# Hand-over of the scaled queries from ScalarE through PSUM to VectorE in the last image's closing phase

A Trainium2 kernel in raw Bass, reviewed for correctness before it was run.

## The reference

~~~python
import numpy as np
import jax
import jax.numpy as jnp
def _softmax(x, axis=-1):
    return jax.nn.softmax(x, axis=axis)
def _gelu(x):
    return jax.nn.gelu(x, approximate=True)
def _silu(x):
    return jax.nn.silu(x)
def _sigmoid(x):
    return jax.nn.sigmoid(x)
def _layernorm(x, axis=-1, eps=1e-5):
    m = jnp.mean(x, axis=axis, keepdims=True)
    v = jnp.var(x, axis=axis, keepdims=True)
    return (x - m) / jnp.sqrt(v + eps)
def _scatter_add(tgt, idx, src, axis=0):
    return tgt.at[idx].add(src)
def _segment_sum(src, seg, n):
    return jax.ops.segment_sum(src, seg, n)
kernel_name = 'mk_conv_preact_d1_conv_nchw256_ec19a6'
def setup_inputs(seed: int = 0):
    np.random.seed(seed)
    _w = jnp.asarray
    def _rec_inputs():
        import jax
        import jax.numpy as jnp
        _gk = jax.random.key(seed)
        x = -0.0002422 + 1 * jax.random.normal(jax.random.fold_in(_gk, 1), (16, 256, 80, 80), jnp.float32)
        return x
    x = _rec_inputs()
    def _L0_conv_setup():
        import jax, jax.numpy as jnp
        import numpy as np
        NUM_HEADS = 8
        key = jax.random.key(seed)
        ks = jax.random.split(key, 6)
        B, C, H, W = (16, 256, 80, 80)
        N = H * W
        x = jax.random.normal(ks[0], (B, C, H, W), dtype=jnp.float32)
        qkv_w = jax.random.normal(ks[1], (3 * C, C), dtype=jnp.float32) * C ** (-0.5)
        qkv_b = jax.random.normal(ks[2], (3 * C,), dtype=jnp.float32) * 0.02
        pos_enc = jax.random.normal(ks[3], (1, N, C), dtype=jnp.float32) * 0.02
        proj_w = jax.random.normal(ks[4], (C, C), dtype=jnp.float32) * C ** (-0.5)
        proj_b = jax.random.normal(ks[5], (C,), dtype=jnp.float32) * 0.02
        return {'x': x, 'qkv_w': qkv_w, 'qkv_b': qkv_b, 'pos_enc': pos_enc, 'proj_w': proj_w, 'proj_b': proj_b}
    _L0_conv_all = _L0_conv_setup()
    _L0_conv_in = {k: v for k, v in _L0_conv_all.items() if k in ('qkv_w', 'qkv_b', 'pos_enc', 'proj_w', 'proj_b', )}
    del _L0_conv_all
    return {
        "x": x,
        "L0_conv_qkv_w": _L0_conv_in["qkv_w"],
        "L0_conv_qkv_b": _L0_conv_in["qkv_b"],
        "L0_conv_pos_enc": _L0_conv_in["pos_enc"],
        "L0_conv_proj_w": _L0_conv_in["proj_w"],
        "L0_conv_proj_b": _L0_conv_in["proj_b"],
    }
def reference(x, L0_conv_qkv_w, L0_conv_qkv_b, L0_conv_pos_enc, L0_conv_proj_w, L0_conv_proj_b):
    import jax
    import jax.numpy as jnp
    def _L0_conv_ref(x, qkv_w, qkv_b, pos_enc, proj_w, proj_b):
        import jax, jax.numpy as jnp
        import numpy as np
        NUM_HEADS = 8
        b1, c1, h1, w1 = x.shape
        h = NUM_HEADS
        xt = x.reshape(b1, c1, -1).transpose(0, 2, 1)
        B, N, C = xt.shape
        qkv = xt @ qkv_w.T + qkv_b
        q, k, v = jnp.split(qkv, 3, axis=-1)
        k = k + pos_enc[:, :N, :]
        q = jax.nn.relu(q)
        k = jax.nn.relu(k)
        def to_heads(t):
            return t.reshape(B, N, h, C // h).transpose(0, 2, 1, 3).reshape(B * h, N, C // h)
        q, k, v = map(to_heads, (q, k, v))
        i, j = (q.shape[-2], k.shape[-2])
        c, d = (k.shape[-1], v.shape[-1])
        q = q.astype(jnp.float32)
        k = k.astype(jnp.float32)
        v = v.astype(jnp.float32)
        z = 1.0 / (jnp.einsum('bic,bc->bi', q, k.sum(axis=1)) + 1e-06)
        if i * j * (c + d) > c * d * (i + j):
            kv = jnp.einsum('bjc,bjd->bcd', k, v)
            out = jnp.einsum('bic,bcd,bi->bid', q, kv, z)
        else:
            qk = jnp.einsum('bic,bjc->bij', q, k)
            out = jnp.einsum('bij,bjd,bi->bid', qk, v, z)
        out = out.reshape(B, h, N, C // h).transpose(0, 2, 1, 3).reshape(B, N, C)
        out = out @ proj_w.T + proj_b
        return out.transpose(0, 2, 1).reshape(b1, c1, h1, w1)
    def _gn(v, G=32, eps=1e-5):
        B_, C_, H_, W_ = v.shape
        g = v.reshape(B_, G, C_ // G, H_, W_)
        m = jnp.mean(g, axis=(2, 3, 4), keepdims=True)
        s = jnp.var(g, axis=(2, 3, 4), keepdims=True)
        return ((g - m) / jnp.sqrt(s + eps)).reshape(v.shape)
    def _ln_c(v, eps=1e-6):
        m = jnp.mean(v, axis=1, keepdims=True)
        s = jnp.var(v, axis=1, keepdims=True)
        return (v - m) / jnp.sqrt(s + eps)
    def _ln_t(v, eps=1e-5):
        m = jnp.mean(v, axis=-1, keepdims=True)
        s = jnp.var(v, axis=-1, keepdims=True)
        return (v - m) / jnp.sqrt(s + eps)
    def _to_tokens(v):
        B_, C_, H_, W_ = v.shape
        return v.reshape(B_, C_, H_ * W_).transpose(0, 2, 1)
    def _from_tokens(t, like):
        B_, C_, H_, W_ = like.shape
        return t.transpose(0, 2, 1).reshape(B_, C_, H_, W_)
    x = x + _L0_conv_ref(_gn(x), L0_conv_qkv_w, L0_conv_qkv_b, L0_conv_pos_enc, L0_conv_proj_w, L0_conv_proj_b)
    return x
_drawn_inputs = setup_inputs
def setup_inputs(seed=0):
    import zlib
    import numpy as np
    out = dict(_drawn_inputs(seed))
    spreads = {}
    factors = {'L0_conv_pos_enc': 8.0, 'L0_conv_proj_b': 2.705}
    for name, (base, spread) in spreads.items():
        noise = np.random.default_rng([zlib.crc32(name.encode()), seed]).standard_normal(out[name].shape)
        drawn = base * np.exp(spread * noise) if base else spread * noise
        out[name] = jnp.asarray(drawn.astype(out[name].dtype))
    for name, factor in factors.items():
        out[name] = (out[name] * factor).astype(out[name].dtype)
    return out
~~~

## The kernel before

This version failed with a data race:

~~~text
RaceCondition: Single-core race (core 0)
WRITE(psK) without proper synchronization with prior op READ(psK) which is Activation instruction #2516, but this WRITE is only synchronized with Activation instructions through #2514.
Prior Instruction I-35605 : ACT Activation wait:S[z_stored1]>=240 out=[dt.float32@zt_set+512:[[1024, 128], [1, 512]]] in=[dt.float32@psK_set+512:[[1024, 128], [1, 512]], dt.float32@consts_set+1:[[2, 128], [1, 1]], 1, 0] func=ActivationFunctionType.Identity  update:S[zt_ready]++1
Current Instruction I-35607 : ACT Activation wait:S[u_ready]>=196 out=[dt.float32@psK_set:[[1024, 128], [1, 1024]]] in=[dt.float32@q_set+11264:[[13312, 128], [1, 1024]], 0, 1, 0] func=ActivationFunctionType.Copy 
~~~

Parts that the change does not touch are left out, as marked.

~~~python
from contextlib import ExitStack
import numpy as np
import concourse.bass as bass
from concourse import mybir
B, C, H, W = 16, 256, 80, 80
N = H * W
HEADS = 8
HD = C // HEADS
P = 128
CC = C // P
GROUP = C // 32
BLK = 512
HALF = BLK // 2
TILES = HALF // P
NBLK = 1 + N // BLK
LAST = NBLK - 1
NHB = N // HALF
HPC = P // HD
GRP1 = 16
QSLOTS = 13
WIN = 12
GN_EPS = 1e-5
Z_EPS = 1e-6
def build(nc, x, wqk_d, wv_d, pw_d, bq_d, bk_d, bv_d, pb_d, pos, ident_d, gavg_d, hmask_d, bmask_d, esel_d, posb_d, y):
    F32 = mybir.dt.float32
    F32R = mybir.dt.float32r
    ALU = mybir.AluOpType
    ACT = mybir.ActivationFunctionType
    AX = mybir.AxisListType
    ctx = ExitStack()
    with ctx:
        def sb(name, shape, dt=F32):
            return ctx.enter_context(nc.sbuf_tensor(name, shape, dt))
        def ps(name, shape):
            return ctx.enter_context(nc.psum_tensor(name, shape, F32))
        def sem(name):
            return ctx.enter_context(nc.semaphore(name))
# ... lines 38 to 83 left out
        psT = ps("psT", [P, BLK])
        psK = ps("psK", [P, 2, BLK])
        psX = ps("psX", [P, 3, BLK])
        zd = nc.dram_tensor("z_rows", (2, P, BLK), F32, kind="Internal").ap()
# ... lines 88 to 138 left out
        den_done = sem("den_done")
        zt_ready = sem("zt_ready")
        z_stored = [sem(f"z_stored{i}") for i in range(2)]
        zb_landed = [sem(f"zb_landed{i}") for i in range(2)]
        up_ready = sem("up_ready")
        rc_ready = sem("rc_ready")
        u_ready = sem("u_ready")
# ... lines 146 to 152 left out
        bk_b = mt
        def size(t):
            return HALF if t == LAST else BLK
        def tokens(t):
            return bass.ds(t * BLK, size(t))
        def x_part(b, t):
            return x[b, :, :, tokens(t)].rearrange("c p n -> p c n")
# ... lines 160 to 179 left out
        def hl_of(t):
            return tail_or(hl_tail[:], hl, t, 4)
        def q_of(n, t):
            return q_tail[:, n % 2] if t == LAST else q[:, ((NBLK - 1) * n + t) % QSLOTS]
        def q_gone(n, t):
            return (n - 2, LAST) if t == LAST else divmod((NBLK - 1) * n + t - QSLOTS, NBLK - 1)
        def xn_of(n, t):
            return xn[:, (NBLK * n + t) % 2, :, 0:size(t)]
        def par(n, h):
            return (NHB * n + h) % 2
        def zb_of(n, t):
            return zb[:, (NBLK * n + t) % 2, :, 0:size(t)]
        def half_no(n, h):
            return NHB * n + h + 1
# ... lines 194 to 244 left out
        def _(sp):
# ... lines 246 to 295 left out
            def load_zb(n, t):
                wait(sp, u_ready, blk_no(n, t) - 2)
                sp.wait_ge(z_stored[t // 8], 16 * (n + 1))
                k = size(t)
                r = 32 * (t % 4) + 8 * (t % 8 // 4)
                rows = zd[t // 8, r:r + 8, 0:k].rearrange("(c h) n -> h c n", c=CC)
# ... lines 302 to 353 left out
            for t in range(NBLK):
                if t >= 4:
                    sp.wait_ge(x_first[t % 4], 16 * (t // 4))
                sp.dma_start(q_of(0, t), x_part(0, t)).then_inc(x_first[t % 4], 16)
                if t == 3:
                    sp.dma_start(gavg[:], gavg_d).then_inc(g_loaded, 16)
# ... lines 360 to 402 left out
        def _(pe):
# ... lines 404 to 413 left out
            def transpose_and_k(n, h):
# ... lines 415 to 424 left out
                for i in range(TILES):
                    s = tok + i * P
                    terms = [(c, a, w) for c in range(CC) for a, w in ((0, 0), (0, 1), (1, 0))]
                    for j, (c, a, w) in enumerate(terms):
                        last = mm(psK[:, par(n, h), i * C:(i + 1) * C], hl_of(t)[:, a, c, s:s + P], wqk[:, w, c, C:2 * C],
                                  start=(j == 0), stop=(j == len(terms) - 1))
                last.then_inc(k_done, 1)
# ... lines 432 to 444 left out
            def query(n, t, m, bank):
                k = size(t)
                terms = [(c, a, w) for c in range(CC) for w, a in ((0, 0), (0, 1), (1, 0))]
                for j, (c, a, w) in enumerate(terms):
# ... lines 449 to 451 left out
            def denominators(n, g, bank):
# ... lines 453 to 455 left out
                for s in range(2):
                    for c in range(CC):
                        w = WIN - 8 * s - 4 * c
                        for j in range(4):
                            t = 8 * g + 4 * s + j
                            if t in blocks:
                                k = size(t)
                                final = t + 4 not in blocks and c == CC - 1
                                last = mm(bank[32 * j:32 * j + 32, 0:k], swin[:, c, w:w + 32], q_of(n, t)[:, c, :],
                                          start=(s == 0 and c == 0), stop=final)
                last.then_inc(den_done, 1)
            def output(n, t, u, banks, bank_free):
                k = size(t)
                pe.wait_ge(ul_ready, blk_no(n, t))
                if t == 0:
# ... lines 471 to 499 left out
            def query_a(n, t):
                qn, qt = q_at(n, t)
                wait(pe, q_saved, two_no(qn, qt, 0) - CC)
                if n > 0 and n < B and t in (1, 3):
                    pe.wait_ge(zt_ready, 2 * (n - 1) + (1 if t == 1 else 2))
                query(qn, qt, 0, 2)
            def query_b(n, t):
# ... lines 507 to 576 left out
            def finish(n):
# ... lines 578 to 581 left out
                out_step(n, 0, uhl)
                denominators(n - 1, 0, psK[:, 0])
                query_b(n, 0)
                kv_product(n - 1, psT)
# ... lines 586 to 588 left out
                query_b(n, 1)
                denominators(n - 1, 1, psK[:, 1])
                def tail_free(m):
                    if m == 0:
# ... lines 593 to 611 left out
        def _(dve):
# ... lines 613 to 659 left out
            def key_add(n, h):
# ... lines 661 to 666 left out
                dve.wait_ge(k_done, half_no(n, h))
                v.tensor_tensor(psK[:, par(n, h), :], psK[:, par(n, h), :], posb[:, s, :], ALU.add).then_inc(kt_ready, 1)
            def key_low(n, h):
                hp = par(n, h)
                dve.wait_ge(kh_ready, half_no(n, h))
                v.scalar_tensor_tensor(out=kk[:, hp, :, 1, :], in0=psK[:, hp, :].rearrange("p (i n) -> p i n", i=TILES),
                                       scalar=0.0, in1=kk[:, hp, :, 0, :].bitcast(F32),
                                       op0=ALU.max, op1=ALU.subtract).then_inc(kl_ready, 1)
            def residual(n, t, banks):
                k = size(t)
                if n == B - 1:
                    dve.wait_ge(x_last[last_slot(t)], last_no(t))
# ... lines 679 to 709 left out
                dve.wait_ge(mh_ready, n + 1)
                v.tensor_tensor(mhl[:, 1, :, :], mt[:], mhl[:, 0, :, :], ALU.subtract).then_inc(ml_ready, 1)
            def invert(n, g, parts=(0, 1)):
                dve.wait_ge(zt_ready, 2 * n + g + 1)
                for i in parts:
                    v.reciprocal(zt[:, g, i * HALF:(i + 1) * HALF], zt[:, g, i * HALF:(i + 1) * HALF]).then_inc(rc_ready, 1)
            def step(n, t):
                junction = not first(n)
                if t == 1 and junction:
                    kv_masked(n - 1, psX[:, 1])
                x_low_t(n, 2 * t)
                key_add(n, 2 * t)
                if t == 1 and junction:
                    invert(n - 1, 0)
                if t == 2 and junction:
                    m_total(n - 1, psX[:, 1])
                for sn, s in stats_at(n, t):
                    block_stats(sn, s)
                key_low(n, 2 * t)
                if t == 0 and junction:
                    g_total(n - 1)
                if has_out(n, t):
                    on, ot = out_of(n, t)
                    residual(on, ot, psX[:, 0:2])
                if t in (3, 4) and junction:
                    invert(n - 1, 1, (t - 3,))
                if t < LAST:
                    x_low_t(n, 2 * t + 1)
                    key_add(n, 2 * t + 1)
                    if t == 0 and junction:
                        key_scale(n - 1, psX[:, 1])
                    if t == 2 and junction:
                        m_low(n - 1)
                    key_low(n, 2 * t + 1)
                if n + 1 < B:
                    if t == 8:
                        gn_channels(n + 1)
                    if t == 9:
                        gn_offsets(n + 1)
                    if t == 10:
                        gn_variance(n + 1)
                    if t == 11:
                        gn_rstd(n + 1)
                if first(n):
                    late_setup(t)
            def late_setup(t):
                if t == 2:
                    dve.wait_ge(late_loaded, 16 * 6)
                if t == 5:
                    for c in range(CC):
                        last = v.tensor_scalar(bvm[:, c, :], bmask, bv[:, c:c + 1], None, ALU.mult)
                    last.then_inc(bvm_ready, 1)
                if t == 7:
                    dve.wait_ge(bpb_done, 1)
                    v.tensor_copy(bpb[:].rearrange("p c n -> p (c n)"), psX[:, 1, :]).then_inc(setup_done, 1)
            def batch(n):
                for t in range(NBLK):
                    step(n, t)
            def u_low(n, t, u):
                dve.wait_ge(up_ready, t + 1)
                v.tensor_tensor(u[:, 1, :, 0:size(t)], psK[:, :, 0:size(t)], u[:, 0, :, 0:size(t)],
                                ALU.subtract).then_inc(ul_ready, 1)
            def finish(n):
                u = [hl[:, 1], hl[:, 2], uhl]
                key_scale(n - 1, psT)
                g_total(n - 1)
                residual(n - 2, LAST - 2, psX[:, 0:2])
                invert(n - 1, 0)
                kv_masked(n - 1, psT)
                residual(n - 2, LAST - 1, psX[:, 0:2])
                m_total(n - 1, psT)
                m_low(n - 1)
                invert(n - 1, 1)
                residual(n - 2, LAST, psX[:, 0:2])
                u_low(n - 1, 0, u[0])
                u_low(n - 1, 1, u[1])
                for t in range(NBLK):
                    residual(n - 1, t, psG if t % 2 else psX[:, 0:2])
                    if t + 2 < NBLK:
                        u_low(n - 1, t + 2, u[(t + 2) % 3])
            v.memset(ones, 1.0)
            v.memset(zeps, Z_EPS)
            v.memset(kvm[:], 0.0)
            v.memset(swin[:], 0.0)
            def first_x(t):
                dve.wait_ge(x_first[t % 4], 16 * (t // 4 + 1))
                for c in range(CC):
                    last = v.bn_stats(stats[:, c, t, :], q_of(0, t)[:, c, :])
                last.then_inc(first_stats, 1)
            for t in range(NBLK):
                first_x(t)
            gn_channels(0)
            gn_offsets(0)
            gn_variance(0)
            gn_rstd(0)
            for n in range(B):
                batch(n)
            finish(B)
        @block.scalar
        def _(act):
            a = nc.scalar.activation
            def gn_root(n):
                act.wait_ge(gn_step, 10 * n + 5)
                a(gtmp[:], gvar[:], ACT.Sqrt).then_inc(gn_sqrt, 1)
            def normalise(n, t):
                src = q_of(0, t) if first(n) else xa_of(t)
                if not first(n):
                    act.wait_ge(xa_landed[slot2(t)], landed2(n - 1, t))
                act.wait_ge(gn_ready, n + 1)
                used = NHB * n + (2 * t - 2 if t else -1)
                wait(act, t_done, used)
                wait(act, xl_ready, used)
                for c in range(CC):
                    last = a(xn_of(n, t)[:, c, :], src[:, c, :], ACT.Identity,
                             bias=nbias[:, c:c + 1], scale=rstd[:, c:c + 1])
                last.then_inc(xn_ready, 1)
            def xn_high(n, t):
                if t == LAST:
                    wait(act, q_done, two_no(n - 1, LAST, 1))
                elif t >= 4:
                    act.wait_ge(q_done, two_no(n, t - 4, 1))
                else:
                    wait(act, q_done, two_no(n - 1, t + 8, 1))
                act.wait_ge(xn_ready, blk_no(n, t))
                a(hl_of(t)[:, 0, :, :], xn_of(n, t), ACT.Copy).then_inc(xh_ready, 1)
            def x_high_t(n, h):
                act.wait_ge(t_done, half_no(n, h))
                wait(act, g_done, half_no(n, h) - 2)
                a(xt[:, par(n, h), 0, :, :].rearrange("p i n -> p (i n)"), psT[:], ACT.Copy).then_inc(xth_ready, 1)
            def key_high(n, h):
                wait(act, g_done, half_no(n, h) - 2)
                act.wait_ge(kt_ready, half_no(n, h))
                a(kk[:, par(n, h), :, 0, :], psK[:, par(n, h), :].rearrange("p (i n) -> p i n", i=TILES),
                  ACT.Relu).then_inc(kh_ready, 1)
            def key_keep(n, h):
                wait(act, ks_done, half_no(n, h) - 2)
                act.wait_ge(kl_ready, half_no(n, h))
                a(kt[:, par(n, h), :], psK[:, par(n, h), :], ACT.Relu).then_inc(kr_ready, 1)
            def save_q(n, t, m, bank):
                if m == 0:
                    wait(act, ul_ready, blk_no(*q_gone(n, t)))
                act.wait_ge(q_done, two_no(n, t, m))
                a(q_of(n, t)[:, m, :], psX[:, bank, 0:size(t)], ACT.Relu, bias=bq[:, m:m + 1]).then_inc(q_saved, 1)
            def u_high(n, t, u, used):
                act.wait_ge(u_ready, blk_no(n, t))
                wait(act, o_done, used)
                a(u[:, 0, :, 0:size(t)], q_of(n, t), ACT.Copy).then_inc(uh_ready, 1)
            def u_step(n, t):
                un, ut = u_of(n, t)
                u_high(un, ut, uhl, two_no(un, ut, 1) - CC)
            def g_copy(n):
                act.wait_ge(g_done, NHB * (n + 1))
                wait(act, ml_ready, n)
                if first(n):
                    act.wait_ge(pos_added, NHB)
                a(mt[:], psG[:, :, C:2 * C], ACT.Copy).then_inc(gl_copied, 1)
            def z_plus(n, g, bank):
                act.wait_ge(den_done, 2 * n + g + 1)
                wait(act, z_stored[g], 16 * n)
                a(zt[:, g, :], bank, ACT.Identity, bias=zeps).then_inc(zt_ready, 1)
            def m_high(n):
                act.wait_ge(m_sum, n + 1)
                wait(act, o_done, CC * NBLK * n)
                a(mhl[:, 0, :, :], mt[:], ACT.Copy).then_inc(mh_ready, 1)
            def step(n, t):
                if t in (1, 3) and not first(n):
                    z_plus(n - 1, t // 2, psX[:, 2])
                x_high_t(n, 2 * t)
                if t == 0 and not first(n):
                    g_copy(n - 1)
                key_high(n, 2 * t)
                if has_q(n, t):
                    save_q(*q_at(n, t), 0, 2)
                key_keep(n, 2 * t)
                nxt = (n, t + 1) if t < LAST else (n + 1, 0)
                if nxt[0] < B:
                    normalise(*nxt)
                    xn_high(*nxt)
                if t == 2 and not first(n):
                    m_high(n - 1)
                if t < LAST:
                    x_high_t(n, 2 * t + 1)
                if has_u(n, t):
                    u_step(n, t)
                if t < LAST:
                    key_high(n, 2 * t + 1)
                    key_keep(n, 2 * t + 1)
                if has_q(n, t):
                    save_q(*q_at(n, t), 1, 0)
                if t == 10 and n + 1 < B:
                    gn_root(n + 1)
            def batch(n):
                for t in range(NBLK):
                    step(n, t)
            def finish(n):
                u = [hl[:, 1], hl[:, 2], uhl]
                def u_last(t):
                    act.wait_ge(u_ready, blk_no(n - 1, t))
                    if t > 0:
                        act.wait_ge(ul_ready, blk_no(n - 1, t - 1))
                    a(psK[:, :, 0:size(t)], q_of(n - 1, t), ACT.Copy)
                    u_high(n - 1, t, u[t % 3], two_no(n - 1, t - 3, 1) if t >= 2 else 0)
                save_q(*q_at(n, 0), 0, 2)
                g_copy(n - 1)
                u_step(n, 0)
                z_plus(n - 1, 0, psK[:, 0])
                save_q(*q_at(n, 0), 1, 0)
                save_q(*q_at(n, 1), 0, 2)
                u_step(n, 1)
                save_q(*q_at(n, 1), 1, 0)
                m_high(n - 1)
                z_plus(n - 1, 1, psK[:, 1])
                for t in range(NBLK):
                    u_last(t)
            act.wait_ge(w_loaded, 16 * 5)
            a(wqk[:, 0, :, :], wqk_raw, ACT.Copy).then_inc(w_high, 1)
            gn_root(0)
            normalise(0, 0)
            xn_high(0, 0)
            for n in range(B):
                batch(n)
            finish(B)
        @block.gpsimd
        def _(pool):
            g = nc.gpsimd
            def xn_low(n, t):
                pool.wait_ge(xh_ready, blk_no(n, t))
                for h in halves(t):
                    s = slice(h % 2 * HALF, h % 2 * HALF + HALF)
                    g.tensor_tensor(hl_of(t)[:, 1, :, s], xn_of(n, t)[:, :, s], hl_of(t)[:, 0, :, s],
                                    ALU.subtract).then_inc(xl_ready, 1)
            def key_sum(n, h):
                if h == 0:
                    return
                both = kacc[:].rearrange("p i n -> p (i n)")
                pool.wait_ge(kr_ready, half_no(n, h))
                if h == 1:
                    wait(pool, ksum_done, n)
                    g.tensor_tensor(both, kt[:, 0, :], kt[:, 1, :], ALU.add).then_inc(ks_done, 2)
                else:
                    wait(pool, ks_done, half_no(n, h) - 1)
                    g.tensor_tensor(both, both, kt[:, par(n, h), :], ALU.add).then_inc(ks_done, 1)
            def scale(n, t):
                pool.wait_ge(zb_landed[(NBLK * n + t) % 2], zb_no(n, t))
                g.tensor_tensor(q_of(n, t), q_of(n, t), zb_of(n, t), ALU.mult).then_inc(u_ready, 1)
            def u_low(n, t, u):
                pool.wait_ge(uh_ready, blk_no(n, t))
                g.tensor_tensor(u[:, 1, :, 0:size(t)], q_of(n, t), u[:, 0, :, 0:size(t)], ALU.subtract).then_inc(ul_ready, 1)
            def step(n, t):
                if has_u(n, t):
                    scale(*u_of(n, t))
                key_sum(n, 2 * t)
                if t < LAST:
                    xn_low(n, t + 1)
                elif n + 1 < B:
                    xn_low(n + 1, 0)
                if has_u(n, t):
                    u_low(*u_of(n, t), uhl)
                if t < LAST:
                    key_sum(n, 2 * t + 1)
            def batch(n):
                for t in range(NBLK):
                    step(n, t)
            pool.wait_ge(w_high, 1)
            g.tensor_tensor(wqk[:, 1, :, :], wqk_raw, wqk[:, 0, :, :], ALU.subtract).then_inc(w_low, 1)
            xn_low(0, 0)
            for n in range(B):
                batch(n)
            for t in (LAST - 1, LAST):
                scale(B - 2, t)
                u_low(B - 2, t, uhl)
            for t in range(NBLK):
                scale(B - 1, t)
def kernel(**inputs):
    import concourse.bacc as bacc
    from concourse.bass_utils import run_bass_kernel_spmd
    x = np.ascontiguousarray(inputs["x"])
    qkv_w = np.asarray(inputs["L0_conv_qkv_w"])
    qkv_b = np.asarray(inputs["L0_conv_qkv_b"])
    proj_w = np.asarray(inputs["L0_conv_proj_w"])
    proj_b = np.asarray(inputs["L0_conv_proj_b"])
    chan = np.arange(P)
    same_head = (chan[:, None] // HD == chan[None, :] // HD)
    row = 32 * np.arange(CC)[None, :, None] + 4 * np.arange(GRP1)[:, None, None] + (chan // HD)[None, None, :]
    esel = (np.arange(P)[:, None, None, None] % 64 == row[None]).reshape(P, GRP1 * CC, P)
    arrays = {
        "x": x.reshape(B, CC, P, N),
        "wqk": np.ascontiguousarray(qkv_w[:2 * C].T).reshape(CC, P, 2 * C),
        "wv": np.ascontiguousarray(qkv_w[2 * C:].T).reshape(CC, P, C),
        "pw": np.ascontiguousarray(proj_w.T).reshape(CC, P, C),
        "bq": np.ascontiguousarray(qkv_b[:C].reshape(CC, P).T),
        "bk": np.ascontiguousarray(qkv_b[C:2 * C].reshape(1, C)),
        "bv": np.ascontiguousarray(qkv_b[2 * C:].reshape(CC, P).T),
        "pb": np.ascontiguousarray(proj_b.reshape(CC, P).T),
        "pos": np.ascontiguousarray(
            np.asarray(inputs["L0_conv_pos_enc"]).reshape(NHB, TILES, P, C).transpose(0, 2, 1, 3)).reshape(NHB, P, TILES * C),
        "ident": np.eye(P, dtype=np.float32),
        "gavg": (chan[:, None] // GROUP == chan[None, :] // GROUP).astype(np.float32) / GROUP,
        "hmask": (chan[:, None] // HD == np.arange(HPC)[None, :]).astype(np.float32),
        "bmask": same_head.astype(np.float32),
        "esel": esel.astype(np.float32),
    }
    arrays = {f"in_{name}": a for name, a in arrays.items()}
    nc = bacc.Bacc("TRN2", target_bir_lowering=False, num_devices=1)
    f32 = mybir.dt.float32
    args = [nc.dram_tensor(name, a.shape, f32, kind="ExternalInput").ap() for name, a in arrays.items()]
    posb = nc.dram_tensor("pos_plus_bk", (NHB, P, TILES * C), f32, kind="Internal").ap()
    y = nc.dram_tensor("y", (B, CC, P, N), f32, kind="ExternalOutput").ap()
    build(nc, *args, posb, y)
    r = run_bass_kernel_spmd(nc, [arrays], core_ids=[0])
    return r.results[0]["y"].reshape(B, C, H, W)
~~~

## The change

After the last image, the key buffer `psK` is free, so ScalarE copies each scaled query block into it. VectorE can then form the low half of the high/low split from PSUM. The change makes the first copy wait until both denominator reads of `psK` have completed. It also makes every copy raise `up_ready`, the semaphore on which VectorE's `u_low` waits.

~~~diff
--- before.py
+++ after.py
@@ -906,9 +906,11 @@
                 def u_last(t):
                     act.wait_ge(u_ready, blk_no(n - 1, t))
                     if t > 0:
                         act.wait_ge(ul_ready, blk_no(n - 1, t - 1))
-                    a(psK[:, :, 0:size(t)], q_of(n - 1, t), ACT.Copy)
+                    else:
+                        act.wait_ge(zt_ready, 2 * n)
+                    a(psK[:, :, 0:size(t)], q_of(n - 1, t), ACT.Copy).then_inc(up_ready, 1)
                     u_high(n - 1, t, u[t % 3], two_no(n - 1, t - 3, 1) if t >= 2 else 0)
                 save_q(*q_at(n, 0), 0, 2)
                 g_copy(n - 1)
                 u_step(n, 0)
~~~

## The check

The check is the build for the chip, then a run in the instruction-level simulator with its race detector on. The run must end, and the outputs must be finite and agree with the reference within bounds. The ways it can end:

A. it passes
B. a data race: two accesses to the same memory (SBUF, PSUM or DRAM) that nothing orders, a PSUM bank conflict among them
C. a semaphore race: a wait that different increments can meet, or an increment or clear that is not ordered with a wait and can change what the wait sees
D. deadlock or hang: instructions wait on each other for ever, whether the build finds the cycle, the simulator stops, or the run times out
E. NaN or inf turns up in an output or on the way
F. wrong values: finite, but they differ from the reference by more than the check allows
G. a read of memory that was never written or still holds another tile's data, or an access out of bounds
H. the build refuses the kernel: no space, an operand or instruction that the hardware rules do not allow, or a check of the builder such as low-precision accumulation
I. the chip stops the program with an error

## The review, before the run

All counts use B = 16, NBLK = 13 and `finish(B)`, so n = 16 and the image handled is 15.

**The reported race on `psK`.** `z_plus(15, 1, psK[:, 1])` reads the bank, and the first `u_last` copy overwrites it on the same engine. `zt_ready` rises once per `z_plus`, two per image, so it reaches 32 exactly when that read completes. The new `act.wait_ge(zt_ready, 2 * n)` waits for 32. Both increments come earlier in ScalarE's own stream, so the wait cannot hang. TensorE's denominator writes are covered by `den_done`. This hazard is closed.

**Later writes of `psK`.** For t > 0 the copy waits `ul_ready >= blk_no(15, t - 1)`. VectorE raises it on completing `u_low(t - 1)`, the only reader of the previous copy. That `u_low` had itself waited for that copy through `up_ready`. Write after read, write after write and the bank conflict are all ordered.

**Counts.** `up_ready` gets 13 increments, and VectorE waits for 1 to 13. GpSimd's `u_low` brings `ul_ready` to 195 over images 0 to 14, and VectorE's 13 continue to 208. VectorE's first increment follows `u_ready >= 196`. That value comes from `scale(15, 0)`, which is behind GpSimd's last `u_low`, so the two incrementing engines look ordered.

**Reuse of the `u` slots.** The three slots are `hl[:, 1]`, `hl[:, 2]` and `uhl`. From t = 2, `u_high` waits `o_done` for the slot's previous use. VectorE's write of the low half comes after `residual(15, t - 2)`, which needs the outputs of that block. These look safe.

**The high half, `u[:, 0]`.** This place deserves the least trust. VectorE runs:

`dve.wait_ge(up_ready, t + 1)`
`v.tensor_tensor(u[:, 1, ...], psK[...], u[:, 0, ...], ALU.subtract)`

It has two inputs. `psK` comes from the copy that now raises `up_ready`. `u[:, 0]` comes from `u_high`, which `u_last` issues after that copy:

`a(psK[...], q_of(n - 1, t), ACT.Copy).then_inc(up_ready, 1)`
`u_high(n - 1, t, u[t % 3], ...)`

`u_high` signals `uh_ready`, and VectorE's `u_low` has no wait on `uh_ready`. GpSimd's version does: `pool.wait_ge(uh_ready, blk_no(n, t))`. Numbering the copy as ScalarE instruction k, VectorE is synchronised through k, while the write of `u[:, 0]` is k + 1.

No other path supplies the edge for t = 0. The preceding `residual(14, LAST)` concerns image 14. ScalarE's next increment of `up_ready` is copy 1, which waits for `ul_ready` from this same `u_low`. `u_high(0)` does not wait for VectorE either, so neither order is enforced.

The overlap is real in time. Block 0 has 2 × 512 elements per partition. By the Trainium skill's ScalarE page, an ACTIVATE with immediate scale and bias takes about 186 + 0.833 × 1024 ns, roughly 1 µs. VectorE may start as soon as the copy completes, when `u_high` is only beginning. It can then read `hl[:, 1]` while that slot still holds an old normalised-x block. All 13 trips have the same gap.

TensorE inherits the gap, because `output` waits only on `ul_ready` before using the split. Raising `up_ready` from `u_high`, or waiting on `uh_ready` in VectorE's `u_low`, would order both inputs.

**Other outcomes.** Shapes agree: `psK[:, :, 0:size(t)]` and `q_of` both carry two chunks of size(t). `psK` is fp32, so the PSUM write is legal. `u_low` has one PSUM input and one SBUF input, which VectorE allows. Stale values would be finite, but the race detector should stop the run before any comparison. The parts of VectorE's and TensorE's closing sequences that are not shown leave a small chance of a deadlock.

Chances: A 3%, B 90%, C 2%, D 3%, E 0%, F 1%, G 1%, H 0%, I 0%.

Forecast: B

## The result

The version failed with a data race.

~~~text
RaceCondition: Single-core race (core 0)
READ(hl) without proper synchronization with prior op WRITE(hl) which is Activation instruction #2518, but this READ is only synchronized with Activation instructions through #2517.
Prior Instruction I-35610 : ACT Activation wait:S[u_ready]>=196 out=[dt.float32r@hl_set+2048:[[8192, 128], [1, 1024]]] in=[dt.float32@q_set+11264:[[13312, 128], [1, 1024]], 0, 1, 0] func=ActivationFunctionType.Copy  update:S[uh_ready]++1
Current Instruction I-28238 : DVE TensorTensor wait:S[up_ready]>=1 out=[dt.float32r@hl_set+3072:[[8192, 128], [1, 1024]]] in=[dt.float32@psK_set:[[1024, 128], [1, 1024]], dt.float32r@hl_set+2048:[[8192, 128], [1, 1024]]] op=AluOpType.subtract  update:S[ul_ready]++1
~~~

## The repair

A later version passed the same check. Against the failing version:

~~~diff
--- before.py
+++ after.py
@@ -134,19 +134,18 @@
         kvm_ready = sem("kvm_ready")
         m_done = sem("m_done")
         m_sum = sem("m_sum")
         mh_ready = sem("mh_ready")
         ml_ready = sem("ml_ready")
         den_done = sem("den_done")
         zt_ready = sem("zt_ready")
         z_stored = [sem(f"z_stored{i}") for i in range(2)]
         zb_landed = [sem(f"zb_landed{i}") for i in range(2)]
-        up_ready = sem("up_ready")
         rc_ready = sem("rc_ready")
         u_ready = sem("u_ready")
         uh_ready = sem("uh_ready")
         ul_ready = sem("ul_ready")
         o_done = sem("o_done")
         out_ready = sem("out_ready")
         wqk_raw = xr[:, 0]
         bmask = zt[:, 0, 0:P]
         bvm = zt[:, 1, 0:CC * P].rearrange("p (c n) -> p c n", c=CC)
@@ -760,19 +759,19 @@
                         last = v.tensor_scalar(bvm[:, c, :], bmask, bv[:, c:c + 1], None, ALU.mult)
                     last.then_inc(bvm_ready, 1)
                 if t == 7:
                     dve.wait_ge(bpb_done, 1)
                     v.tensor_copy(bpb[:].rearrange("p c n -> p (c n)"), psX[:, 1, :]).then_inc(setup_done, 1)
             def batch(n):
                 for t in range(NBLK):
                     step(n, t)
             def u_low(n, t, u):
-                dve.wait_ge(up_ready, t + 1)
+                dve.wait_ge(uh_ready, blk_no(n, t))
                 v.tensor_tensor(u[:, 1, :, 0:size(t)], psK[:, :, 0:size(t)], u[:, 0, :, 0:size(t)],
                                 ALU.subtract).then_inc(ul_ready, 1)
             def finish(n):
                 u = [hl[:, 1], hl[:, 2], uhl]
                 key_scale(n - 1, psT)
                 g_total(n - 1)
                 residual(n - 2, LAST - 2, psX[:, 0:2])
                 invert(n - 1, 0)
                 kv_masked(n - 1, psT)
@@ -903,19 +902,19 @@
                     step(n, t)
             def finish(n):
                 u = [hl[:, 1], hl[:, 2], uhl]
                 def u_last(t):
                     act.wait_ge(u_ready, blk_no(n - 1, t))
                     if t > 0:
                         act.wait_ge(ul_ready, blk_no(n - 1, t - 1))
                     else:
                         act.wait_ge(zt_ready, 2 * n)
-                    a(psK[:, :, 0:size(t)], q_of(n - 1, t), ACT.Copy).then_inc(up_ready, 1)
+                    a(psK[:, :, 0:size(t)], q_of(n - 1, t), ACT.Copy)
                     u_high(n - 1, t, u[t % 3], two_no(n - 1, t - 3, 1) if t >= 2 else 0)
                 save_q(*q_at(n, 0), 0, 2)
                 g_copy(n - 1)
                 u_step(n, 0)
                 z_plus(n - 1, 0, psK[:, 0])
                 save_q(*q_at(n, 0), 1, 0)
                 save_q(*q_at(n, 1), 0, 2)
                 u_step(n, 1)
                 save_q(*q_at(n, 1), 1, 0)
~~~

## Which parts matter

Each of these was run through the same check:

- only the part of the repair at lines 769 to 769 (from `dve.wait_ge(up_ready, t + 1)`) of the failing version: passed the check
- only the part of the repair at lines 912 to 912 (from `a(psK[:, :, 0:size(t)], q_of(n - 1, t), ACT.Copy).then_inc(up_ready, 1`) of the failing version: deadlocked ("DeadlockException: Deadlock detected! / simulate(): machine quiescent with 19 timeline(s) still parked — deadlock: /   core 0 I-22773: parked on SemWait { wait: SyncWait { sync_type: semaphore, id: 192, ant_name: Some("ul_ready"), wait_mode: sem_ge_imm, wait_value: Some(196), wait_reg: None }, receive_overhead_ns: 12 }")

## Why

The fault is a hand-over signal raised one instruction too early. In the closing phase, VectorE's `u_low` reads two things that ScalarE writes: `psK`, and the high half `u[:, 0]`. ScalarE writes them in two instructions, in this order:

`a(psK[:, :, 0:size(t)], q_of(n - 1, t), ACT.Copy).then_inc(up_ready, 1)`
`u_high(n - 1, t, u[t % 3], two_no(n - 1, t - 3, 1) if t >= 2 else 0)`

VectorE waits only for the first: `dve.wait_ge(up_ready, t + 1)`. The write of the high half raises `uh_ready`, which VectorE's `u_low` does not wait on.

The message fits the first trip. VectorE's wait is `S[up_ready]>=1`, so t is 0. ScalarE's prior instruction waits `S[u_ready]>=196`, and 196 = 13 × 15 + 0 + 1 is block 0 of image 15. That instruction writes 1024 elements at `hl_set+2048` and raises `uh_ready`, so it is `u_high`. VectorE reads the same 1024 elements as its second input and writes its result at `hl_set+3072`. The copy is ScalarE #2517 and `u_high` is #2518. VectorE is synchronised through #2517 only.

The runs of parts decide what cures it. Replacing VectorE's wait with `dve.wait_ge(uh_ready, blk_no(n, t))` passed alone, with the copy still raising `up_ready`. Each `u_high` adds one to `uh_ready`. The 195 blocks of images 0 to 14 take it to 195, so 196 arrives only with `u_high` of block 0. The copy stands before `u_high` in ScalarE's stream, and the check accepts this one wait for both inputs. For the high half this is a real ordering edge, so it cures the reported fault and does not merely silence the check; for `psK` it rests on ScalarE finishing the copy before `u_high`.

Removing `.then_inc(up_ready, 1)` alone deadlocked. In VectorE's order, `u_low` of block 0 comes before the loop and still waits for `up_ready` to reach 1, but no line shown raises it any more. That `u_low` would have taken `ul_ready` from 195 to 196. Two of the lines shown need 196: TensorE's `pe.wait_ge(ul_ready, blk_no(n, t))` for block 0, and ScalarE's `u_last(1)`, which stands after `u_last(0)`. The message shows a wait for 196 but does not name the engine. This is a missing signal, not a cycle.

That partial version equals the kernel before the change plus the `zt_ready` wait. The added increment therefore did supply a signal that the old wait needed. It was attached to the instruction that finishes only half of the data.

Deleting `up_ready` and its increment is tidying once the wait has moved. The line `act.wait_ge(zt_ready, 2 * n)` has nothing to do with this fault. It stays in the passing version, and the earlier `psK` race is not reported again.

The evidence does not settle whether later trips would also be reported, because the run stopped at the first. The same two lines serve all 13 trips. Moving the `up_ready` increment onto `u_high` instead was not run.

## On a chip

It could do harm: the Trainium skill's architecture page says the engines run in parallel and synchronise only through semaphores, and nothing here makes VectorE wait for the high half. Where it read old contents of the slot, the low half would be the query minus a stale value, and high plus low would no longer give the query. How often that would happen depends on timing and was not run; ScalarE may write far enough ahead for some or all elements to come out right.

## The review in hindsight

The forecast was right in letter and cause. The deciding step was to list both inputs of VectorE's `u_low`, find the ScalarE instruction that writes each, and see that "VectorE is synchronised through k, while the write of `u[:, 0]` is k + 1". The tool said the same with #2517 and #2518. Comparing with GpSimd's version, which has `pool.wait_ge(uh_ready, blk_no(n, t))`, pointed to the missing edge. The suggested wait on `uh_ready` is the single line that passed when run alone.

Two statements reach further than their support. "`output` waits only on `ul_ready`" was said although part of `output` is left out, so only that one wait could be seen. The timing paragraph says "The overlap is real in time", but it shows only that the two instructions can overlap, which makes a stale read possible but does not show that one occurs. By the rates on the skill pages, ScalarE moves about 0.83 ns per element and VectorE in its 1× mode about 1.04, so VectorE might trail the writer. Neither point affects the forecast, since the detector asks for an ordering edge.

## What to carry to other kernels

When a wait is added or moved, list every input of the waiting instruction, find the last instruction that writes each of them, on whichever engine, and check that a wait covers every one of those writes. If one engine produces two inputs in sequence, a signal on the first says nothing about the second, while here a wait on the second satisfied the check for both. When an increment is removed, move its waiter in the same edit: removing only the increment deadlocked here, and moving only the wait passed.
